# A change to a kernel

A Trainium2 kernel in raw Bass. Each change is traced through the code before it is run; then its result is given, and at the end why.

## The inputs

From the reference program:

~~~python
kernel_name = 'mk_flamingo_gated_d1_seqx_r8_4a3878'
~~~

The reference program's inputs, by name, type and shape:

~~~text
x: float32 [16, 128, 128]
ctx_1024: float32 [16, 128, 128]
g_xattn: float32 [1]
g_ffn: float32 [1]
L0_xattn_Wq: float32 [128, 128]
L0_xattn_bq: float32 [128]
L0_xattn_Wk: float32 [128, 128]
L0_xattn_bk: float32 [128]
L0_xattn_Wv: float32 [128, 128]
L0_xattn_bv: float32 [128]
L0_xattn_Wo: float32 [128, 128]
L0_xattn_bo: float32 [128]
L0_ffn_gate_w: float32 [128, 8]
L0_ffn_gate_b: float32 [8]
L0_ffn_w1: float32 [8, 128, 512]
L0_ffn_b1: float32 [8, 512]
L0_ffn_w2: float32 [8, 512, 128]
L0_ffn_b2: float32 [8, 128]
~~~

## The kernel

This version passes the check below. Parts that the changes do not touch are left out, as marked.

~~~python
import numpy as np
import concourse.bass as bass
from concourse import mybir
from contextlib import ExitStack
SEQS, QLEN, D = 16, 128, 128
HEADS, HD = 16, 8
EXPERTS, HID = 8, 512
TOKENS = SEQS * QLEN
P = 128
CHUNK = 4
CT = CHUNK * QLEN
CHUNKS = SEQS // CHUNK
PAIRS = HEADS // 2
TERMS = 6
SLOTS = 8
HALVES = 2
ROWS = 64
RING = 2
NPART = 3
VW = HD + 1
VZ = 2 * VW
HC = HID // P
CAP = TOKENS + P
TILES = TOKENS // P + EXPERTS - 1
XW = D + EXPERTS
RW = 144
SCALE_AT, SHIFT_AT, TOKEN_AT = XW, XW + 1, XW + 2
WROW = HID + HC * D + HC
WARM = 10
EPS = 1e-5
EXP_LEAST = -87.33654475
GROUP = CHUNK
GROUPS = SEQS // GROUP
EARLY = -(-((SEQS - GROUP) * QLEN - EXPERTS * (P - 1)) // P)
LATE = TILES - EARLY
FIRST_PACK = (("wk", D), ("bk", 1), ("wq", D), ("bq", 1), ("ident", P), ("bv", 1))
VALUE_PACK = (("wv", D),)
LATE_PACK = (("wo", D), ("wog", EXPERTS), ("gate_w", EXPERTS), ("centre", P), ("wo_rows", D), ("bo_col", 1),
             ("expert_no", EXPERTS), ("region", EXPERTS), ("upto", EXPERTS * EXPERTS), ("tiles_no", TILES),
             ("token_no", SEQS), ("row_no", 1), ("spare", RW))
HALF_PACK = (("identb", P), ("before", P))
ROW_PACK = (("bo", D), ("bog", EXPERTS), ("gate_b", EXPERTS), ("gates", 2))
TERM_PARTS = {"q": (0, 1, 2, 0, 1, 0), "k": (0, 0, 0, 1, 1, 2)}
def build(nc, io):
    fp32, bf16 = mybir.dt.float32, mybir.dt.bfloat16
    i32, u32 = mybir.dt.int32, mybir.dt.uint32
    ALU, ACT, AX = mybir.AluOpType, mybir.ActivationFunctionType, mybir.AxisListType
    ds = bass.ds
    rows_dram = nc.dram_tensor("rows_dram", [EXPERTS * CAP + P, RW], fp32, kind="Internal").ap()
    with ExitStack() as ctx:
        def sb(name, shape, dt=fp32):
            return ctx.enter_context(nc.sbuf_tensor(name, shape, dt))
        def sem(name):
            return ctx.enter_context(nc.semaphore(name))
# ... lines 55 to 57 left out
        def field(pack, fields, name, width=None):
            at = 0
            for n, w in fields:
                if n == name:
                    return packs[pack][:, at:at + (width or w)]
                at += w
# ... lines 64 to 69 left out
        identb, before = (field("half", HALF_PACK, n) for n, _ in HALF_PACK)
# ... lines 71 to 103 left out
        found = sb("found", E3, u32)
        chosenb = [sb(f"chosenb{g}", [P, GROUP + 1, EXPERTS], bf16) for g in range(GROUPS)]
        apart, lead, pickno, esum, erec, w_a, w_b, weight, place = (
            sb(n, [P, SEQS]) for n in ("apart", "lead", "pickno", "esum", "erec", "w_a", "w_b", "weight", "place"))
# ... lines 108 to 112 left out
        past = sb("past", [P, LATE, EXPERTS])
        tile_e, tile_r, tile_at, tile_end = (sb(n, [P, LATE]) for n in ("tile_e", "tile_r", "tile_at", "tile_end"))
        bases, limit, limit_step = sb("bases", [P, GROUPS, EXPERTS]), sb("limit", [P, EXPERTS + 1]), sb("limit_step", [P, EXPERTS])
        again, token = (sb(n, [P, TILES], i32) for n in ("again", "token"))
        past_limit = sb("past_limit", [P, LATE, EXPERTS])
        first_at = sb("first_at", [P, 1])
        tab = sb("tab", [1, 2 * TILES], i32)
        R, LOADS, FETCH = 6, 12, 4
        FLYING, HELD = 2, 3
        assert EARLY < R
        spaces = {n: stack[n][:, :, :, :].rearrange("p c g t -> p (c g t)").bitcast(fp32) for n in "qk"}
        used = {"q": 0, "k": 0}
        def take(n, place_):
            used[place_] += n
            assert used[place_] <= spaces[place_].shape[-1]
            return spaces[place_][:, used[place_] - n:used[place_]]
        wexp = sb("wexp", [P, EXPERTS, WROW])
        w1cur = [take(HID + HC, "q") for u in range(R)]
        rows = [take(RW, "q") for t in range(TILES)]
        scaled = [take(D, "q") for u in range(R)]
        rowsT = [take(P, "q") for u in range(R)]
        hidT = [take(HC * P, "k").rearrange("p (c t) -> p c t", c=HC) for u in range(R)]
        result = [take(D, "k") for t in range(TILES)]
        pairs = [ctx.enter_context(nc.psum_tensor(f"pair{i}", [P, 2 * CT], fp32)) for i in range(3)]
        act_bank, dve_bank = (ctx.enter_context(nc.psum_tensor(f"bank{i}", [P, CT], fp32)) for i in (6, 7))
        bank = [pair[:, k * CT:(k + 1) * CT] for pair in pairs for k in range(2)]
        bank += [act_bank[:, :], dve_bank[:, :]]
        pv_out = act_bank[:, 0:HALVES * P].rearrange("p (t q) -> p t q", t=HALVES)
        heads_turned = act_bank[:, 256:384]
        max_turned = act_bank[0:4 * PAIRS, 384:384 + P // 2].bitcast(bf16)
        pv_turned = dve_bank[:, 0:HALVES * P]
        projected = dve_bank[:, 256:256 + XW]
        gate_x = dve_bank[:, 392:392 + CHUNK * EXPERTS]
        ranks = dve_bank[:, 424:424 + (GROUP + 1) * EXPERTS].rearrange("p (t e) -> p t e", e=EXPERTS)
        s_first, s_wv, s_row, s_half, s_late, s_b2 = (
            sem(f"{n}_loaded") for n in ("first_pack", "value_pack", "row_pack", "half_pack", "late_pack", "b2_rows"))
        s_xin = [sem(f"x_{c}_loaded") for c in range(CHUNKS)]
        s_cin = [sem(f"ctx_{c}_loaded") for c in range(CHUNKS)]
        s_slots = [sem(f"other_slots_{c}_filled") for c in range(CHUNKS)]
        s_clear = {n: sem(f"{n}_stack_cleared") for n in "kq"}
        s_ones, s_vzero, s_azero = sem("ones_ready"), sem("v_columns_ready"), sem("act_bank_cleared")
        s_gates, s_spare = sem("gates_ready"), sem("spare_stored")
        s_veps, s_rstd, s_shift1 = sem("variance_plus_eps_ready"), sem("rstd_ready"), sem("row_shift_and_std_ready")
        s_xn = {e: sem(f"xn_ready_by_{e}") for e in ("act", "dve", "pool")}
        s_xt, s_xtc = sem("xn_transposed"), sem("xnT_ready")
        s_proj, s_high, s_rest, s_mid, s_low = (
            {n: sem(f"{n}_{what}") for n in "kq"} for what in ("projected", "high_ready", "rest_ready", "middle_ready", "low_ready"))
        s_stack = {n: [sem(f"{n}_stack_{c}_filled") for c in range(CHUNKS)] for n in "kq"}
        s_v, s_vc = sem("v_projected"), sem("v_ready")
        s_gwp, s_gwc, s_gox, s_wog = (sem(n) for n in ("gate_centred", "gwc_ready", "gate_products_ready", "wog_ready"))
        s_xgp, s_xg, s_xb = sem("x_gate_products_ready"), sem("x_gate_ready"), sem("x_plus_bias_ready")
        s_pool, s_chain = sem("pool_own_order"), sem("dve_own_order")
        s_s1, s_mx, s_nm, s_mt, s_mtc = (sem(n) for n in (
            "score_halves_ready", "maxima_halves_taken", "max_split", "max_transposed", "max_copied"))
        s_mrow = [sem(f"max_rows_stored_{u}") for u in range(4)]
        s_s2, s_exp, s_pv, s_ot, s_ott = (sem(n) for n in (
            "shifted_halves_ready", "probs_halves_ready", "pv_done", "pv_evacuated", "pv_transposed"))
        s_rs, s_norm, s_ht, s_htc, s_wo, s_x1 = (sem(n) for n in (
            "sums_inverted", "heads_normalised", "heads_transposed", "headsT_ready", "output_projected", "x1_ready"))
        s_st2, s_ag2, s_veps2, s_rstd2 = (sem(n) for n in ("x1_stats_ready", "x1_moments_ready", "x1_veps_ready", "x1_rstd_ready"))
        s_shift, s_gexp, s_oh, s_rank, s_routed = (sem(n) for n in (
            "gate_logits_shifted", "gate_exp_ready", "choice_ready", "ranks_ready", "row_places_ready"))
        s_scat, s_scat_last = [sem(f"first_rows_scattered_{u}") for u in range(FLYING)], sem("last_rows_scattered")
        s_base = sem("next_group_bases_ready")
        s_token = sem("tokens_found")
        s_again = sem("rows_read_again_marked")
        s_taba, s_tabb = sem("early_table_ready"), sem("late_table_ready")
        s_tile = [sem(f"tile_loaded_{u}") for u in range(LOADS)]
        s_out = [sem(f"results_stored_{u}") for u in range(FLYING)]
        s_xb2_early = sem("early_rows_with_b2_ready")
        s_wexp, s_b2g, s_w1 = sem("expert_weights_loaded"), sem("b2_gated"), sem("w1_in_place")
        s_z, s_tt, s_ttc, s_up, s_ra, s_rv, s_down, s_xb2, s_res = (sem(n) for n in (
            "rows_scaled", "rows_transposed", "rowsT_ready", "hidden_ready", "relu_by_act", "relu_by_dve",
            "expert_out_ready", "rows_with_b2_ready", "result_ready"))
        class Order:
            def __init__(self, eng, s):
                self.eng, self.sem, self.n, self.at = eng, s, 0, {}
            def after(self, ins):
                self.mark(ins, None)
                self.eng.wait_ge(self.sem, self.n)
            def mark(self, ins, what):
                self.n += 1
                ins.then_inc(self.sem, 1)
                self.at[what] = self.n
            def need(self, what):
                self.eng.wait_ge(self.sem, self.at[what])
        def wait(eng, s, value):
            if value > 0:
                eng.wait_ge(s, value)
        def chunk(c):
            return slice(c * CHUNK, (c + 1) * CHUNK)
        def tok(u):
            return slice(u * QLEN, (u + 1) * QLEN)
        def seq_of(n):
            return n // CHUNK, tok(n % CHUNK)
        ALL_STACK = 16 * TERMS
        LAG_MT, LAG_S2, LAG_PV, LAG_HT = 1, 3, 4, 5
        ACT_ROWS = 2
        FRONT_K, FRONT_Q, FRONT_G = {2: 2, 6: 3}, {3: 2, 7: 3}, {4: 2, 8: 3}
        ROUTE, PLACE = {9: 0, 13: 1}, {11: 0, 15: 1}
        def items(n):
            return [n - lag if 0 <= n - lag < SEQS else None for lag in (0, LAG_MT, LAG_S2, LAG_PV, LAG_HT)]
        def pair_uses():
            for n in range(SEQS):
                q, _, s, _, _ = items(n)
                for t in range(HALVES):
                    if s is not None:
                        yield "shifted", s, t
                    if q is not None:
                        yield "score", q, t
                if n in FRONT_K:
                    yield "k", FRONT_K[n], 0
                if n in FRONT_Q:
                    yield "q", FRONT_Q[n], 0
        uses = list(pair_uses())
        home = {use: k % 3 for k, use in enumerate(uses)}
        ahead = {use: uses[k - 3] if k >= 3 else ("start", k, 0) for k, use in enumerate(uses)}
        for k, s in enumerate(range(SEQS - LAG_S2, SEQS)):
            for t, last in enumerate((("score", SEQS - 1, 0), ("shifted", SEQS - LAG_S2 - 1, 1))):
                home["shifted", s, t] = home[last]
                ahead["shifted", s, t] = ("shifted", s - 1, t) if k else last
        spare_pair = home["score", SEQS - 1, 1]
        assert sorted({home["shifted", SEQS - 1, 0], home["shifted", SEQS - 1, 1], spare_pair}) == [0, 1, 2]
        late_turned, late_projected = bank[2 * spare_pair], bank[2 * spare_pair + 1][:, 0:XW]
        late_sums = bank[2 * home["shifted", SEQS - 1, 0]][:, 0:HALVES * P].rearrange("p (t q) -> p t q", t=HALVES)
# ... lines 238 to 242 left out
        def front_bank(n, c):
            if c < 2:
                return bank[{"k": (0, 3), "q": (2, 5)}[n][c]]
            return bank[2 * home[n, c, 0]]
        def turned_bank(c):
            return bank[(1, 4)[c]] if c < 2 else bank[2 * home["k", c, 0] + 1]
        def value_bank(c):
            return bank[6] if c < 2 else bank[2 * home["q", c, 0] + 1]
        def group(g):
            return slice(g * GROUP, (g + 1) * GROUP)
        def out_place(t):
            return bank[5 + (t - EARLY + 1) % 2][:, 0:D]
        block = ctx.enter_context(nc.Block())
        @block.sync
        def _(sp):
            def load_x(c):
                sp.dma_start(x[:, chunk(c), 0:D], io["x"][:, chunk(c), :]).then_inc(s_xin[c], 16)
            def load_ctx(c):
                sp.dma_start(ctxT[:, c * CT:(c + 1) * CT], io["ctxT"][:, c * CT:(c + 1) * CT]).then_inc(s_cin[c], 16)
            def slots(c):
                zeros = io["zeros"].to_broadcast([2 * HD, PAIRS * CT])
                for n, slot, source in (("k", 6, io["minus"]), ("k", 7, zeros), ("q", 6, zeros), ("q", 7, zeros)):
                    sp.dma_start(stack[n][slot:P:SLOTS, c].rearrange("r g t -> r (g t)"), source).then_inc(s_slots[c], 16)
# ... lines 266 to 275 left out
            def fill_lower(n, c):
                fill(n, c, 1)
                fill(n, c, 2)
# ... lines 279 to 292 left out
            def padding():
                sp.dma_start(b2g[:, :, :].rearrange("p e d -> p (e d)"), io["b2"].to_broadcast([P, EXPERTS * D])).then_inc(s_b2, 16)
                sp.wait_ge(s_late, 16)
                fronts = rows_dram[0:EXPERTS * CAP, :].rearrange("(e r) w -> r e w", r=CAP)[0:P]
                sp.dma_start(fronts, spare.unsqueeze(1).to_broadcast([P, EXPERTS, RW])).then_inc(s_spare, 16)
                sp.dma_start(rows_dram[EXPERTS * CAP:EXPERTS * CAP + P, :], spare).then_inc(s_spare, 16)
# ... lines 299 to 310 left out
            def first_row(t):
                return sp.value_load(tab[0:1, TILES + t:TILES + t + 1], min_val=0, max_val=EXPERTS * CAP)
            def load_tile(t, first):
                wait(sp, s_z, t - FETCH + 1)
                sp.dma_start(rows[t], rows_dram[ds(first, P), :]).then_inc(s_tile[t % LOADS], 16)
            sp.wait_ge(s_taba, 1)
            for u in range(FLYING):
                sp.wait_ge(s_scat[u], 16 * len(range(u, SEQS - GROUP, FLYING)))
            for t in range(EARLY):
                load_tile(t, first_row(t))
            sp.wait_ge(s_tabb, 1)
            held = [first_row(t) for t in range(EARLY, EARLY + HELD)]
            sp.wait_ge(s_spare, 32)
# ... lines 324 to 329 left out
        def _(pool):
            order = Order(pool, s_pool)
            G = nc.gpsimd
# ... lines 333 to 337 left out
            def powers(c):
                pool.wait_ge(s_veps, c + 1)
                G.tensor_tensor(rstd[:, chunk(c)], veps[:, chunk(c)], power[:, chunk(c)], ALU.pow).then_inc(s_rstd, 1)
                pool.wait_ge(s_rstd, c + 1)
                order.after(G.tensor_tensor(shift[:, chunk(c)], mv[:, chunk(c), 0], rstd[:, chunk(c)], ALU.mult))
                order.after(G.tensor_scalar(shift[:, chunk(c)], shift[:, chunk(c)], -1.0, 0.0, ALU.mult, ALU.add))
                G.tensor_tensor(std[:, chunk(c)], veps[:, chunk(c)], rstd[:, chunk(c)], ALU.mult).then_inc(s_shift1, 1)
            def normalise(c):
                wait(pool, s_xt, c - RING + 1)
                for b in range(CHUNK):
                    at = c * CHUNK + b
                    ins = G.tensor_scalar(xn[c % RING][:, b, :], x[:, at, 0:D], rstd[:, at:at + 1], shift[:, at:at + 1],
                                          ALU.mult, ALU.add)
                ins.then_inc(s_xn["pool"], 1)
            def lower_parts(n, c):
                pool.wait_ge(s_rest[n], c + 1)
                if c >= RING:
                    pool.wait_ge(s_stack[n][c - RING], ALL_STACK)
                order.after(G.tensor_copy(part[n][c % RING][:, 1, :], rest[n][c % RING][:, :]))
                G.tensor_tensor(part[n][c % RING][:, 2, :], rest[n][c % RING][:, :], part[n][c % RING][:, 1, :], ALU.subtract)\
                 .then_inc(s_low[n], 1)
# ... lines 359 to 366 left out
            def powers2(g):
                pool.wait_ge(s_veps2, g + 1)
                G.tensor_tensor(rstd2[:, group(g)], veps2[:, group(g)], power[:, group(g)], ALU.pow).then_inc(s_rstd2, 1)
            def scatter(seqs):
                for t in seqs:
                    pool.wait_ge(s_routed, t // GROUP + 1)
                    if t < SEQS - GROUP:
                        wait(pool, s_scat[t % FLYING], 16 * (t // FLYING))
                    pool.indirect_dma_start(rows_dram, bass.IndirectOffsetOnAxis(ap=rowpos[:, t:t + 1], axis=0),
                                            routed[:, t, :], None).then_inc(s_scat[t % FLYING] if t < SEQS - GROUP else s_scat_last, 16)
            def split_max(n):
                pool.wait_ge(s_mx, HALVES * (n + 1))
                wait(pool, s_mt, n - 1)
                order.after(G.tensor_copy(nmax[n % 2][:, :, 0, :], smax[n % 2][:, :, :]))
                G.tensor_tensor(nmax[n % 2][:, :, 1, :], smax[n % 2][:, :, :], nmax[n % 2][:, :, 0, :], ALU.subtract)\
                 .then_inc(s_nm, 1)
            def gate_b2():
                pool.wait_ge(s_b2, 16)
                G.tensor_scalar(b2g[:, :, :].rearrange("p e d -> p (e d)"), b2g[:, :, :].rearrange("p e d -> p (e d)"),
                                gates[:, 1:2], 0.0, ALU.mult, ALU.add).then_inc(s_b2g, 1)
# ... lines 387 to 432 left out
            def find_tokens(t):
                if t == EARLY:
                    pool.wait_ge(s_again, 1)
                pool.wait_ge(s_tile[t % LOADS], 16 * (t // LOADS + 1))
                G.tensor_tensor(token[:, t:t + 1], rows[t][:, TOKEN_AT:TOKEN_AT + 1].bitcast(i32), again[:, t:t + 1], ALU.add)\
                 .then_inc(s_token, 1)
            def add_b2(t):
                e = pool.value_load(tab[0:1, t:t + 1], min_val=0, max_val=EXPERTS - 1)
                pool.wait_ge(s_tile[t % LOADS], 16 * (t // LOADS + 1))
                G.tensor_tensor(result[t], rows[t][:, 0:D], b2g[:, ds(e, 1), :].rearrange("p a d -> p (a d)"), ALU.add)                 .then_inc(s_xb2_early, 1)
            pool.wait_ge(s_taba, 1)
            pool.wait_ge(s_b2g, 1)
            for t in range(EARLY):
# ... lines 446 to 456 left out
        def _(act):
            A = nc.scalar.activation
# ... lines 459 to 467 left out
            def high(n, c):
                act.wait_ge(s_proj[n], c + 1)
                if c >= RING:
                    act.wait_ge(s_stack[n][c - RING], ALL_STACK)
                A(part[n][c % RING][:, 0, :], front_bank(n, c), ACT.Identity, bias=bk if n == "k" else bq)\
                    .then_inc(s_high[n], 1)
            def middle(n):
                act.wait_ge(s_rest[n], 1)
                A(part[n][0][:, 1, :], rest[n][0][:, :], ACT.Copy).then_inc(s_mid[n], 1)
            def turn_out(c):
                act.wait_ge(s_xt, c + 1)
                wait(act, s_xg, c - RING + 1)
                A(xnT[c % RING][:, :], turned_bank(c), ACT.Copy).then_inc(s_xtc, 1)
            def values(c):
                act.wait_ge(s_v, c + 1)
                for r in range(2):
                    at = r * (VZ + VW)
                    ins = A(vall[:, chunk(c), :, at:at + HD].rearrange("p b j d -> p (b j) d"),
                            value_bank(c).rearrange("p (m r d) -> p m r d", r=2, d=HD)[:, :, r, :], ACT.Copy)
                ins.then_inc(s_vc, 1)
# ... lines 488 to 507 left out
            def exponent(s, t):
                if t == 0:
                    wait(act, s_pv, s - 1)
                act.wait_ge(s_s2, HALVES * s + t + 1)
                A(probs[s % 2][:, t].rearrange("p h g q -> p (h g q)"), pairs[home["shifted", s, t]][:, :], ACT.Exp,
                  scale=HD ** -0.5).then_inc(s_exp, 1)
            def gate_exp(g):
                act.wait_ge(s_shift, g + 1)
                A(escore[:, group(g), :], shifted[:, group(g), :], ACT.Exp).then_inc(s_gexp, 1)
            def copy_max(m, turned=max_turned):
                wait(act, s_mrow[m % 4], 16 * (m // 4))
                if m >= 2:
                    act.wait_ge(s_mrow[(m - 2) % 4], 16 * ((m - 2) // 4 + 1))
                A(nmaxT[m % 2][:, :], turned, ACT.Copy).then_inc(s_mtc, 1)
            def copy_sums(v, out=pv_out):
                wait(act, s_ott, v - 1)
                A(oT[v % 2][:, :, :], out, ACT.Copy).then_inc(s_ot, 1)
            def copy_heads(h, turned=heads_turned):
                wait(act, s_wo, h)
                A(headsT[:, :], turned, ACT.Identity, bias=bv).then_inc(s_htc, 1)
            for n in range(SEQS):
# ... lines 529 to 545 left out
                    act.wait_ge(s_mtc, m + 1)
                    act.dma_start(qst[6:P:32, c, :, u], nmaxT[m % 2][:, :]).then_inc(s_mrow[m % 4], 16)
                if n - 1 in ROUTE:
                    gate_exp(ROUTE[n - 1])
                if s is not None:
                    exponent(s, 1)
                if n in FRONT_K:
                    high("k", FRONT_K[n])
                    turn_out(FRONT_K[n])
                if n in FRONT_Q:
                    high("q", FRONT_Q[n])
                    values(FRONT_Q[n])
            exponent(13, 0)
            act.wait_ge(s_ht, 12)
            act.wait_ge(s_mt, 16)
            copy_max(15, late_max)
            copy_heads(11, late_heads)
            exponent(13, 1)
            act.wait_ge(s_pv, 13)
            copy_sums(12)
            exponent(14, 0)
            exponent(14, 1)
            act.wait_ge(s_pv, 14)
            copy_sums(13)
            exponent(15, 0)
            act.wait_ge(s_ht, 13)
            copy_heads(12, late_heads)
            exponent(15, 1)
            gate_exp(2)
            act.wait_ge(s_pv, 15)
            copy_sums(14)
            act.wait_ge(s_ht, 14)
            copy_heads(13, late_heads)
            act.wait_ge(s_pv, 16)
            copy_sums(15, late_sums)
            act.wait_ge(s_ht, 15)
            copy_heads(14, late_heads)
            act.wait_ge(s_ht, 16)
            copy_heads(15, last_heads)
            def copy_w1(t):
                e = act.value_load(tab[0:1, t:t + 1], min_val=0, max_val=EXPERTS - 1)
                A(w1cur[t % R], wexp[:, ds(e, 1), HC * D:WROW].rearrange("p a w -> p (a w)"), ACT.Copy).then_inc(s_w1, 1)
            def scale_rows(t):
                act.wait_ge(s_tile[t % LOADS], 16 * (t // LOADS + 1))
                wait(act, s_tt, t - R + 1)
                A(scaled[t % R], rows[t][:, 0:D], ACT.Identity, bias=rows[t][:, SHIFT_AT:SHIFT_AT + 1],
                  scale=rows[t][:, SCALE_AT:SCALE_AT + 1]).then_inc(s_z, 1)
            def turn_rows(t):
                act.wait_ge(s_tt, t + 1)
                wait(act, s_up, t - R + 1)
                A(rowsT[t % R], bank[0][:, 0:P], ACT.Copy).then_inc(s_ttc, 1)
            def relu(t):
                act.wait_ge(s_up, t + 1)
                wait(act, s_down, t - R + 1)
                for c in range(HC if t < EARLY else HC - 1):
                    ins = A(hidT[t % R][:, c, :], bank[1 + t % 2][:, c * P:(c + 1) * P], ACT.Relu,
                            bias=w1cur[t % R][:, HID + c:HID + c + 1])
                ins.then_inc(s_ra, 1)
            act.wait_ge(s_taba, 1)
            act.wait_ge(s_wexp, 16 * EXPERTS)
            for t in range(EARLY):
                copy_w1(t)
                if t == 2:
                    gate_exp(GROUPS - 1)
            scale_rows(0)
            for t in range(TILES + 1):
                if t + 1 < TILES and t + 1 != EARLY:
                    scale_rows(t + 1)
                if t < TILES:
                    turn_rows(t)
                if t > 0:
                    relu(t - 1)
                if t + 1 == EARLY:
                    scale_rows(t + 1)
        @block.vector
        def _(dve):
            order = Order(dve, s_chain)
            V = nc.vector
            V.memset(onesb[:, :], 1.0).then_inc(s_ones, 1)
            V.memset(qst[:, 0].rearrange("p g t -> p (g t)").bitcast(fp32), 0.0).then_inc(s_clear["q"], 1)
            for g in range(GROUPS):
                V.memset(chosenb[g][:, GROUP, :], 0.0)
            V.memset(done[:, EXPERTS:EXPERTS + 1], 0.0)
            V.memset(again[:, 0:EARLY], 0)
            V.memset(limit[:, EXPERTS:EXPERTS + 1], float(EXPERTS * CAP + P))
            V.memset(routed[:, :, SCALE_AT:RW], 0.0)
            def first_stats(c):
                dve.wait_ge(s_xin[c], 16)
                for b in range(c * CHUNK, (c + 1) * CHUNK):
                    ins = V.bn_stats(stats[:, b, :], x[:, b, 0:D])
                order.after(ins)
                for b in range(c * CHUNK, (c + 1) * CHUNK):
                    ins = V.bn_aggr(mv[:, b, :], stats[:, b, :])
                order.after(ins)
                V.tensor_scalar(veps[:, chunk(c)], mv[:, chunk(c), 1], EPS, None, ALU.add).then_inc(s_veps, 1)
            def take_rest(n, c):
                dve.wait_ge(s_high[n], c + 1)
                wait(dve, s_low[n], c - RING + 1)
                V.scalar_tensor_tensor(out=rest[n][c % RING][:, :], in0=front_bank(n, c), scalar=bk if n == "k" else bq,
                                       in1=part[n][c % RING][:, 0, :], op0=ALU.add, op1=ALU.subtract).then_inc(s_rest[n], 1)
            def low_part(n):
                dve.wait_ge(s_mid[n], 1)
                V.tensor_tensor(part[n][0][:, 2, :], rest[n][0][:, :], part[n][0][:, 1, :], ALU.subtract).then_inc(s_low[n], 1)
            def x_gate(c, where):
                V.tensor_tensor(x[:, chunk(c), D:XW], where.rearrange("p (t e) -> p t e", e=EXPERTS),
                                std[:, chunk(c)].unsqueeze(2).to_broadcast([P, CHUNK, EXPERTS]), ALU.mult).then_inc(s_xg, 1)
            first_stats(0)
            dve.wait_ge(s_rstd, 1)
            for b in range(CHUNK - 1):
                ins = V.tensor_scalar(xn[0][:, b, :], x[:, b, 0:D], mv[:, b, 0:1], rstd[:, b:b + 1], ALU.subtract, ALU.mult)
            ins.then_inc(s_xn["dve"], 1)
            take_rest("k", 0)
            first_stats(1)
            low_part("k")
            dve.wait_ge(s_gwp, 1)
            V.tensor_copy(gwc[:, :], bank[7][:, 0:EXPERTS]).then_inc(s_gwc, 1)
            take_rest("q", 0)
            low_part("q")
            take_rest("k", 1)
            first_stats(2)
            dve.wait_ge(s_late, 16)
            V.tensor_copy(routed[:, :, TOKEN_AT].bitcast(i32), token_no.bitcast(i32))
# ... lines 668 to 678 left out
            def by_head(out):
                return out.rearrange("p (j w) -> p j w", w=32)[:, :, 0:VZ].rearrange("p j (r d) -> p j r d", r=2)
# ... lines 681 to 687 left out
            def moments(j):
                dve.wait_ge(s_x1, j + 1)
                V.bn_stats(stats2[:, j, :], routed[:, j, 0:D]).then_inc(s_st2, 1)
            def gather_moments(j):
                dve.wait_ge(s_st2, j + 1)
                V.bn_aggr(mv2[:, j, :], stats2[:, j, :]).then_inc(s_ag2, 1)
            def second_veps(g):
                dve.wait_ge(s_ag2, GROUP * (g + 1))
                V.tensor_scalar(veps2[:, group(g)], mv2[:, group(g), 1], EPS, None, ALU.add).then_inc(s_veps2, 1)
            GE = [P, GROUP, EXPERTS]
            def wide(a):
                return a.unsqueeze(2).to_broadcast(GE)
            def all_rows(a):
                return a.unsqueeze(1).to_broadcast(GE)
            def scale_logits(g):
                dve.wait_ge(s_rstd2, g + 1)
                of = group(g)
                order.mark(V.tensor_tensor(logit[:, of, :], routed[:, of, D:XW], wide(rstd2[:, of]), ALU.mult), "logit")
            def bias_logits(g):
                of = group(g)
                order.need("logit")
                order.mark(V.tensor_tensor(logit[:, of, :], logit[:, of, :], all_rows(gate_b), ALU.add), "logit")
            def sort_logits(g):
                order.need("logit")
                for t in range(g * GROUP, (g + 1) * GROUP):
                    ins = V.max(top[:, t, :], logit[:, t, :])
                order.mark(ins, "top")
            def shift_logits(g):
                of = group(g)
                order.need("top")
                V.tensor_tensor(shifted[:, of, :], top[:, of, :], top[:, of, 0:1].to_broadcast(GE), ALU.subtract)\
                 .then_inc(s_shift, 1)
            def find_experts(g):
                order.need("top")
                for t in range(g * GROUP, (g + 1) * GROUP):
                    ins = V.max_index(found[:, t, :], top[:, t, :], logit[:, t, :])
                order.mark(ins, "found")
            def how_far_apart(g):
                of = group(g)
                order.need("found")
                order.mark(V.tensor_tensor(apart[:, of], found[:, of, 1], found[:, of, 0], ALU.subtract), "apart")
            def take_lead(g):
                of = group(g)
                dve.wait_ge(s_shift, g + 1)
                order.need("apart")
                order.mark(V.scalar_tensor_tensor(out=lead[:, of], in0=shifted[:, of, 1], scalar=EXP_LEAST, in1=apart[:, of],
                                                  op0=ALU.is_gt, op1=ALU.mult), "lead")
            def pick_later(g):
                of = group(g)
                order.need("lead")
                order.mark(V.scalar_tensor_tensor(out=pickno[:, of], in0=lead[:, of], scalar=0.0, in1=found[:, of, 0],
                                                  op0=ALU.max, op1=ALU.add), "pick")
            def mark_choice(g):
                order.need("pick")
                V.tensor_tensor(chosenb[g][:, 0:GROUP, :], all_rows(expert_no), wide(pickno[:, group(g)]), ALU.is_equal)\
                 .then_inc(s_oh, 1)
            def sum_scores(g):
                of = group(g)
                dve.wait_ge(s_gexp, g + 1)
                V.reduce_sum(esum[:, of], escore[:, of, :], axis=AX.X)
                V.scalar_tensor_tensor(out=w_a[:, of], in0=lead[:, of], scalar=0.0, in1=escore[:, of, 1],
                                       op0=ALU.is_gt, op1=ALU.mult)
                order.mark(V.scalar_tensor_tensor(out=w_b[:, of], in0=lead[:, of], scalar=0.0, in1=escore[:, of, 0],
                                                  op0=ALU.is_le, op1=ALU.mult), "sums")
            def invert_sums(g):
                of = group(g)
                order.need("sums")
                V.reciprocal(erec[:, of], esum[:, of])
                order.mark(V.tensor_tensor(weight[:, of], w_a[:, of], w_b[:, of], ALU.add), "weight")
            def weigh_rows(g):
                of = group(g)
                order.need("weight")
                order.mark(V.tensor_tensor(weight[:, of], weight[:, of], erec[:, of], ALU.mult), "weight")
            def scale_rows(g):
                of = group(g)
                order.need("weight")
                order.mark(V.tensor_tensor(routed[:, of, SCALE_AT], weight[:, of], rstd2[:, of], ALU.mult), "scale")
            def shift_rows(g):
                of = group(g)
                order.need("scale")
                V.scalar_tensor_tensor(out=routed[:, of, SHIFT_AT], in0=mv2[:, of, 0], scalar=-1.0, in1=routed[:, of, SCALE_AT],
                                       op0=ALU.mult, op1=ALU.mult)
            def base(g):
                return region if g == 0 else bases[:, g, :] if g < GROUPS else limit[:, 0:EXPERTS]
            def add_bases(g, ranks=ranks):
                of = group(g)
                order.mark(V.tensor_tensor(hit[:, of, :], ranks[:, 0:GROUP, :], all_rows(base(g)), ALU.add), "hit")
                V.tensor_tensor(base(g + 1), ranks[:, GROUP, :], base(g), ALU.add).then_inc(s_base, 1)
            def keep_chosen(g):
                of = group(g)
                order.need("hit")
                order.mark(V.tensor_tensor(hit[:, of, :], hit[:, of, :], chosenb[g][:, 0:GROUP, :], ALU.mult), "hit")
            def sum_places(g):
                of = group(g)
                order.need("hit")
                order.mark(V.reduce_sum(place[:, of], hit[:, of, :], axis=AX.X), "place")
            def round_places(g):
                of = group(g)
                order.need("place")
                V.tensor_copy(rowpos[:, of], place[:, of]).then_inc(s_routed, 1)
            E88 = [P, EXPERTS, EXPERTS]
            def find_ends(tiles, of_each):
                shape = [P, tiles, EXPERTS]
                order.after(V.tensor_tensor(tab8[:, :, :], upto, of_each.unsqueeze(1).to_broadcast(E88), ALU.mult))
                order.after(V.reduce_sum(ends[:, :], tab8[:, :, :], axis=AX.X))
                order.after(V.tensor_tensor(past[:, 0:tiles, :], ends[:, :].unsqueeze(1).to_broadcast(shape),
                                            tiles_no[:, 0:tiles].unsqueeze(2).to_broadcast(shape), ALU.is_le))
                order.after(V.reduce_sum(tile_e[:, 0:tiles], past[:, 0:tiles, :], axis=AX.X))
            def sum_steps(tiles):
                shape = [P, tiles, EXPERTS]
                V.tensor_tensor(past_limit[:, :, :], past[:, :, :], limit_step[:, :].unsqueeze(1).to_broadcast(shape), ALU.mult)
                order.after(V.tensor_tensor(past[:, 0:tiles, :], past[:, 0:tiles, :],
                                            adjust[:, :].unsqueeze(1).to_broadcast(shape), ALU.mult))
                order.after(V.reduce_sum(tile_r[:, 0:tiles], past[:, 0:tiles, :], axis=AX.X))
            E5 = [P, EARLY, EXPERTS]
            early_past_ends = past[:, 0:EARLY, :]
            def count_early():
                dve.wait_ge(s_base, GROUPS - 1)
                order.mark(V.tensor_tensor(count_i[:, :], base(GROUPS - 1), region, ALU.subtract), "count")
            def whole_tiles():
                order.need("count")
                order.mark(V.tensor_scalar(count_i[:, :], count_i[:, :], 7, None, ALU.arith_shift_right), "count")
            def keep_whole():
                order.need("count")
                order.mark(V.tensor_copy(full[:, :], count_i[:, :]), "full")
            def strip_by_whole():
                order.need("full")
                order.mark(V.tensor_scalar(adjust[:, :], full[:, :], -float(P), float(CAP), ALU.mult, ALU.add), "adjust")
            def whole_up_to():
                order.mark(V.tensor_tensor(tab8[:, :, :], upto, full[:, :].unsqueeze(1).to_broadcast(E88), ALU.mult), "tab8")
            def early_ends():
                order.need("tab8")
                order.mark(V.reduce_sum(ends[:, :], tab8[:, :, :], axis=AX.X), "ends")
            def early_past():
                order.need("ends")
                order.mark(V.tensor_tensor(early_past_ends, ends[:, :].unsqueeze(1).to_broadcast(E5),
                                           tiles_no[:, 0:EARLY].unsqueeze(2).to_broadcast(E5), ALU.is_le), "past")
            def early_expert():
                order.need("past")
                order.mark(V.reduce_sum(tile_e[:, 0:EARLY], early_past_ends, axis=AX.X), "early_expert")
            def early_steps():
                order.need("early_expert")
                order.mark(V.tensor_tensor(early_past_ends, early_past_ends, adjust[:, :].unsqueeze(1).to_broadcast(E5), ALU.mult),
                           "steps")
            def early_experts_out():
                V.tensor_scalar(tab[:, 0:EARLY], tile_e[0:1, 0:EARLY], float(EXPERTS - 1), None, ALU.min)
            def early_rows():
                order.need("steps")
                order.mark(V.reduce_sum(tile_r[:, 0:EARLY], early_past_ends, axis=AX.X), "early_rows")
            def early_starts():
                order.mark(V.tensor_scalar(tile_at[:, 0:EARLY], tiles_no[:, 0:EARLY], float(P), float(P), ALU.mult, ALU.add),
                           "early_starts")
            def early_rows_out():
                order.need("early_rows")
                order.need("early_starts")
                V.tensor_tensor(tab[:, TILES:TILES + EARLY], tile_at[0:1, 0:EARLY], tile_r[0:1, 0:EARLY], ALU.add).then_inc(s_taba, 1)
            def early_done():
                order.after(V.tensor_tensor(behind[:, :], full[:, :], ends[:, :], ALU.subtract))
                order.after(V.tensor_scalar(behind[:, :], behind[:, :], float(EARLY), 0.0, ALU.add, ALU.max))
                order.after(V.tensor_tensor(done[:, 0:EXPERTS], behind[:, :], full[:, :], ALU.min))
                order.after(V.tensor_tensor(behind[:, :], done[:, 1:EXPERTS + 1], done[:, 0:EXPERTS], ALU.subtract))
                V.tensor_scalar(first_at[:, :], done[:, 0:1], float(P), float(P), ALU.mult, ALU.add)
            def late_table():
                dve.wait_ge(s_base, GROUPS)
                V.tensor_tensor(limit_step[:, :], limit[:, 1:EXPERTS + 1], limit[:, 0:EXPERTS], ALU.subtract)
                order.after(V.scalar_tensor_tensor(out=count_i[:, :], in0=limit[:, 0:EXPERTS], scalar=float(P - 1), in1=region,
                                                   op0=ALU.add, op1=ALU.subtract))
                order.after(V.tensor_scalar(count_i[:, :], count_i[:, :], 7, None, ALU.arith_shift_right))
                order.after(V.tensor_copy(left[:, :], count_i[:, :]))
                order.after(V.tensor_tensor(left[:, :], left[:, :], done[:, 0:EXPERTS], ALU.subtract))
                order.after(V.tensor_tensor(adjust[:, :], behind[:, :], left[:, :], ALU.subtract))
                order.after(V.tensor_scalar(adjust[:, :], adjust[:, :], float(P), float(CAP), ALU.mult, ALU.add))
                find_ends(LATE, left[:, :])
                sum_steps(LATE)
                order.after(V.tensor_scalar(tile_at[:, :], tiles_no[:, 0:LATE], float(P), first_at[:, 0:1], ALU.mult, ALU.add))
                order.after(V.tensor_tensor(tile_r[:, :], tile_at[:, :], tile_r[:, :], ALU.add))
                order.after(V.reduce_sum(tile_end[:, :], past_limit[:, :, :], axis=AX.X))
                order.after(V.tensor_scalar(tile_end[:, :], tile_end[:, :], limit[:, 0:1], -float(P), ALU.add, ALU.add))
                V.tensor_scalar(tab[:, EARLY:TILES], tile_e[0:1, :], float(EXPERTS - 1), None, ALU.min)
                V.tensor_tensor(tab[:, TILES + EARLY:2 * TILES], tile_r[0:1, :], tile_end[0:1, :], ALU.min).then_inc(s_tabb, 1)
                order.after(V.tensor_tensor(tile_at[:, :], tile_r[:, :], tile_end[:, :], ALU.subtract))
                V.tensor_scalar(again[:, EARLY:TILES], tile_at[:, :], row_no, float(TOKENS), ALU.is_gt, ALU.mult).then_inc(s_again, 1)
            def weighted_heads(v, out=pv_turned):
                turned = by_head(out)
                wait(dve, s_norm, v - 1)
                V.reciprocal(rsum[v % 2][:, :, :], turned[:, :, :, HD]).then_inc(s_rs, 1)
                dve.wait_ge(s_rs, v + 1)
                wait(dve, s_ht, v - 1)
                V.tensor_tensor(heads_out[v % 2][:, :, :, :], turned[:, :, :, 0:HD],
                                rsum[v % 2][:, :, :].unsqueeze(3).to_broadcast([P, PAIRS, 2, HD]), ALU.mult).then_inc(s_norm, 1)
            def add_x(h, projected=projected):
                dve.wait_ge(s_xb, h // CHUNK + 1)
                V.scalar_tensor_tensor(out=routed[:, h, 0:XW], in0=projected, scalar=gates[:, 0:1], in1=x[:, h, :],
                                       op0=ALU.mult, op1=ALU.add).then_inc(s_x1, 1)
            for n in range(SEQS):
                q, m, s, v, h = items(n)
                g0, g1, g2, g3 = (ROUTE.get(n - k) for k in range(4))
                j = n - LAG_HT - 1
                if g0 is not None:
                    moments(j)
                    gather_moments(j)
                    second_veps(g0)
                maxima(q, 0)
                if g1 is not None:
                    shift_logits(g1)
                    find_experts(g1)
                if g2 is not None:
                    pick_later(g2)
                if g3 is not None:
                    keep_chosen(g3)
                    scale_rows(g3)
                if j >= 0 and g0 is None:
                    moments(j)
                if g2 is not None:
                    mark_choice(g2)
                if g3 is not None:
                    sum_places(g3)
                    shift_rows(g3)
                maxima(q, 1)
# ... lines 907 to 945 left out
                    take_lead(g1)
                if g2 is not None:
                    add_bases(g2)
                    weigh_rows(g2)
            dve.wait_ge(s_ott, 12)
            dve.wait_ge(s_wo, 11)
            dve.wait_ge(s_rank, 2)
            weighted_heads(11)
            add_x(10)
            weigh_rows(1)
            add_bases(1)
            moments(10)
            scale_rows(1)
            keep_chosen(1)
            gather_moments(10)
            shift_rows(1)
            sum_places(1)
            round_places(1)
            dve.wait_ge(s_wo, 12)
            add_x(11, late_projected)
            moments(11)
            gather_moments(11)
            second_veps(2)
            dve.wait_ge(s_ott, 13)
            weighted_heads(12)
            scale_logits(2)
            bias_logits(2)
            sort_logits(2)
            shift_logits(2)
            find_experts(2)
            how_far_apart(2)
            take_lead(2)
            pick_later(2)
            mark_choice(2)
            dve.wait_ge(s_ott, 14)
            weighted_heads(13)
            dve.wait_ge(s_wo, 13)
            add_x(12, late_projected)
            dve.wait_ge(s_rank, 3)
            add_bases(2, late_ranks)
            sum_scores(2)
            keep_chosen(2)
            invert_sums(2)
            sum_places(2)
            weigh_rows(2)
            moments(12)
            scale_rows(2)
            gather_moments(12)
            shift_rows(2)
            round_places(2)
            dve.wait_ge(s_ott, 15)
            weighted_heads(14)
            dve.wait_ge(s_ott, 16)
            weighted_heads(15, last_turned)
            dve.wait_ge(s_wo, 14)
            add_x(13, late_projected)
            moments(13)
            gather_moments(13)
            dve.wait_ge(s_wo, 15)
            add_x(14, last_projected)
            moments(14)
            gather_moments(14)
            dve.wait_ge(s_wo, 16)
            add_x(15, late_projected)
            moments(SEQS - 1)
            gather_moments(SEQS - 1)
            second_veps(GROUPS - 1)
            count_early()
            whole_tiles()
            keep_whole()
            strip_by_whole()
            whole_up_to()
            early_ends()
            scale_logits(GROUPS - 1)
            early_past()
            bias_logits(GROUPS - 1)
            early_expert()
            sort_logits(GROUPS - 1)
            early_steps()
            shift_logits(GROUPS - 1)
            early_experts_out()
            find_experts(GROUPS - 1)
            early_rows()
            early_starts()
            how_far_apart(GROUPS - 1)
            early_rows_out()
            take_lead(GROUPS - 1)
            pick_later(GROUPS - 1)
            mark_choice(GROUPS - 1)
            sum_scores(GROUPS - 1)
            invert_sums(GROUPS - 1)
            weigh_rows(GROUPS - 1)
            scale_rows(GROUPS - 1)
            dve.wait_ge(s_rank, GROUPS)
            add_bases(GROUPS - 1)
            shift_rows(GROUPS - 1)
            keep_chosen(GROUPS - 1)
            sum_places(GROUPS - 1)
            round_places(GROUPS - 1)
            early_done()
            late_table()
            def expert_of(t):
                return dve.value_load(tab[0:1, t:t + 1], min_val=0, max_val=EXPERTS - 1)
            def copy_w1(t, e):
                wait(dve, s_up, t - R + 1)
                wait(dve, s_ra, t - R + 1)
                V.tensor_copy(w1cur[t % R], wexp[:, ds(e, 1), HC * D:WROW].rearrange("p a w -> p (a w)")).then_inc(s_w1, 1)
            def add_b2(t, e):
                dve.wait_ge(s_b2g, 1)
                dve.wait_ge(s_tile[t % LOADS], 16 * (t // LOADS + 1))
                V.tensor_tensor(result[t], rows[t][:, 0:D], b2g[:, ds(e, 1), :].rearrange("p a d -> p (a d)"), ALU.add)\
                 .then_inc(s_xb2, 1)
            def relu(t):
                dve.wait_ge(s_up, t + 1)
                dve.wait_ge(s_w1, t + 1)
                c = HC - 1
                V.tensor_scalar(hidT[t % R][:, c, :], bank[3 + t % 2][:, 0:P], w1cur[t % R][:, HID + c:HID + c + 1], 0.0,
                                ALU.add, ALU.max).then_inc(s_rv, 1)
            def add_out(t):
                dve.wait_ge(s_down, t + 1)
                if t < EARLY:
                    dve.wait_ge(s_xb2_early, t + 1)
                else:
                    dve.wait_ge(s_xb2, t - EARLY + 1)
                V.scalar_tensor_tensor(out=result[t], in0=out_place(t), scalar=gates[:, 1:2], in1=result[t],
                                       op0=ALU.mult, op1=ALU.add).then_inc(s_res, 1)
            dve.wait_ge(s_tabb, 1)
            dve.wait_ge(s_w1, EARLY)
            AHEAD = 2
            for t in range(2):
                add_out(t)
            first_late = [(t, expert_of(t)) for t in range(EARLY, EARLY + AHEAD)]
            for t, e in first_late:
                copy_w1(t, e)
            for t in range(2, EARLY):
                add_out(t)
            for t, e in first_late:
                add_b2(t, e)
            for t in range(EARLY + AHEAD, TILES + 3):
                if EARLY <= t - 2 < TILES:
                    relu(t - 2)
                if EARLY <= t - 3 < TILES:
                    add_out(t - 3)
                if t < TILES:
                    e = expert_of(t)
                    copy_w1(t, e)
                    add_b2(t, e)
        @block.tensor
        def _(pe):
            M, T = nc.tensor.matmul, nc.tensor.transpose
            def project_k(c):
                pe.wait_ge(s_cin[c], 16)
                M(front_bank("k", c), wk, ctxT[:, c * CT:(c + 1) * CT], start=True, stop=True).then_inc(s_proj["k"], 1)
            def turn_x(c):
                for t in range(CHUNK):
                    ins = T(turned_bank(c)[:, t * P:(t + 1) * P], xn[c % RING][:, t, :], ident)
                ins.then_inc(s_xt, 1)
            def project_q(c):
                pe.wait_ge(s_xtc, c + 1)
                M(front_bank("q", c), wq, xnT[c % RING][:, :], start=True, stop=True).then_inc(s_proj["q"], 1)
            def project_v(c):
                for b in range(CHUNK):
                    at = c * CHUNK + b
                    ins = M(value_bank(c)[:, b * D:(b + 1) * D], ctxT[:, at * QLEN:(at + 1) * QLEN], wv, start=True, stop=True)
                ins.then_inc(s_v, 1)
            def gate_of_x(c, where):
                for b in range(CHUNK):
                    ins = M(where[:, b * EXPERTS:(b + 1) * EXPERTS], xnT[c % RING][:, tok(b)], gate_w, start=True, stop=True)
                return ins
            def keep_warm(times, where=bank[5]):
                for k in range(times):
                    M(where, onesb[:, :], onesb[:, 0:1].to_broadcast([P, CT]), start=True, stop=True)
# ... lines 1118 to 1140 left out
            def rows64(hp):
                return slice(ROWS * hp, ROWS * (hp + 1))
# ... lines 1143 to 1203 left out
            def turn_max(m, out=max_turned):
                pe.wait_ge(s_nm, m + 1)
                T(out, nmax[m % 2][:, :, :, :].rearrange("p h s g -> p (h s g)"), identb).then_inc(s_mt, 1)
            def turn_heads(h, out=heads_turned):
                pe.wait_ge(s_norm, h + 1)
                T(out, heads_out[h % 2][:, :, :, :].rearrange("p j r d -> p (j r d)"), ident).then_inc(s_ht, 1)
            def turn_sums(v, out=pv_turned):
                pe.wait_ge(s_ot, v + 1)
                for half in range(HALVES):
                    ins = T(out[:, half * P:(half + 1) * P], oT[v % 2][:, half, :], ident)
                ins.then_inc(s_ott, 1)
            def project_out(h, out=projected):
                pe.wait_ge(s_htc, h + 1)
                M(out, headsT[:, :], wox, start=True, stop=True).then_inc(s_wo, 1)
# ... lines 1218 to 1309 left out
            keep_warm(8, bank[2 * home["shifted", SEQS - 1, 0]])
            rank(GROUPS - 1)
            pe.wait_ge(s_wexp, 16 * EXPERTS)
            def turn_rows(t):
                pe.wait_ge(s_z, t + 1)
                wait(pe, s_ttc, t)
                T(bank[0][:, 0:P], scaled[t % R], ident).then_inc(s_tt, 1)
# ... lines 1317 to 1325 left out
            def down(t):
                if t == EARLY:
                    pe.wait_ge(s_tabb, 1)
                e = pe.value_load(tab[0:1, t:t + 1], min_val=0, max_val=EXPERTS - 1)
                wait(pe, s_res, t - 1)
                if t >= EARLY:
# ... lines 1332 to 1344 left out
def kernel(x, ctx_1024, g_xattn, g_ffn, L0_xattn_Wq, L0_xattn_bq, L0_xattn_Wk, L0_xattn_bk, L0_xattn_Wv, L0_xattn_bv,
# ... lines 1346 to 1353 left out
    def by_parity(w):
        return w.reshape(PAIRS, 2, HD, -1).transpose(1, 2, 0, 3).reshape(D, -1)
# ... lines 1356 to 1360 left out
    values = {
# ... lines 1362 to 1368 left out
        "expert_no": np.tile(e.astype(f), (P, 1)), "region": np.tile((e * CAP + P).astype(f), (P, 1)),
        "upto": np.tile((e[None, :] <= e[:, None]).astype(f).reshape(1, -1), (P, 1)),
        "tiles_no": np.tile(np.arange(TILES, dtype=f), (P, 1)),
# ... lines 1372 to 1384 left out
    for name, v in arrays.items():
        v = np.ascontiguousarray(v)
        feed[f"in_{name}"] = v
        io[name] = nc.dram_tensor(f"in_{name}", v.shape, mybir.dt.from_np(v.dtype), kind="ExternalInput").ap()
    io["out"] = nc.dram_tensor("out", [TOKENS, D], mybir.dt.float32, kind="ExternalOutput").ap()
# ... lines 1390 to 1393 left out
~~~

## The check

Each version is built for the chip and then run in the instruction-level simulator with its race detector on. The run must end, and the outputs must be finite and agree with the reference within bounds. A version can fail by a data race, a semaphore race, a deadlock, NaN or inf, wrong values, a read of memory that it has not written, or a refusal by the build. The simulator fills memory that was never written with NaN and refuses most reads of bytes that still belong to an earlier tile.

## Change 1, to the kernel above

~~~diff
--- before.py
+++ after.py
@@ -176,7 +176,7 @@
         s_base = sem("next_group_bases_ready")
         s_token = sem("tokens_found")
         s_again = sem("rows_read_again_marked")
-        s_taba, s_tabb = sem("early_table_ready"), sem("late_table_ready")
+        s_early_e, s_taba, s_tabb = (sem(n) for n in ("early_experts_ready", "early_table_ready", "late_table_ready"))
         s_tile = [sem(f"tile_loaded_{u}") for u in range(LOADS)]
         s_out = [sem(f"results_stored_{u}") for u in range(FLYING)]
         s_xb2_early = sem("early_rows_with_b2_ready")
@@ -601,12 +601,11 @@
                     ins = A(hidT[t % R][:, c, :], bank[1 + t % 2][:, c * P:(c + 1) * P], ACT.Relu,
                             bias=w1cur[t % R][:, HID + c:HID + c + 1])
                 ins.then_inc(s_ra, 1)
-            act.wait_ge(s_taba, 1)
+            gate_exp(GROUPS - 1)
+            act.wait_ge(s_early_e, 1)
             act.wait_ge(s_wexp, 16 * EXPERTS)
             for t in range(EARLY):
                 copy_w1(t)
-                if t == 2:
-                    gate_exp(GROUPS - 1)
             scale_rows(0)
             for t in range(TILES + 1):
                 if t + 1 < TILES and t + 1 != EARLY:
@@ -830,7 +829,7 @@
                 order.mark(V.tensor_tensor(early_past_ends, early_past_ends, adjust[:, :].unsqueeze(1).to_broadcast(E5), ALU.mult),
                            "steps")
             def early_experts_out():
-                V.tensor_scalar(tab[:, 0:EARLY], tile_e[0:1, 0:EARLY], float(EXPERTS - 1), None, ALU.min)
+                V.tensor_scalar(tab[:, 0:EARLY], tile_e[0:1, 0:EARLY], float(EXPERTS - 1), None, ALU.min).then_inc(s_early_e, 1)
             def early_rows():
                 order.need("steps")
                 order.mark(V.reduce_sum(tile_r[:, 0:EARLY], early_past_ends, axis=AX.X), "early_rows")
@@ -1001,17 +1000,17 @@
             add_x(13, late_projected)
             moments(13)
             gather_moments(13)
+            count_early()
             dve.wait_ge(s_wo, 15)
             add_x(14, last_projected)
             moments(14)
             gather_moments(14)
+            whole_tiles()
             dve.wait_ge(s_wo, 16)
             add_x(15, late_projected)
             moments(SEQS - 1)
             gather_moments(SEQS - 1)
             second_veps(GROUPS - 1)
-            count_early()
-            whole_tiles()
             keep_whole()
             strip_by_whole()
             whole_up_to()
@@ -1021,9 +1020,9 @@
             bias_logits(GROUPS - 1)
             early_expert()
             sort_logits(GROUPS - 1)
+            early_experts_out()
+            shift_logits(GROUPS - 1)
             early_steps()
-            shift_logits(GROUPS - 1)
-            early_experts_out()
             find_experts(GROUPS - 1)
             early_rows()
             early_starts()
@@ -1034,13 +1033,13 @@
             mark_choice(GROUPS - 1)
             sum_scores(GROUPS - 1)
             invert_sums(GROUPS - 1)
-            weigh_rows(GROUPS - 1)
-            scale_rows(GROUPS - 1)
             dve.wait_ge(s_rank, GROUPS)
             add_bases(GROUPS - 1)
+            weigh_rows(GROUPS - 1)
+            keep_chosen(GROUPS - 1)
+            scale_rows(GROUPS - 1)
+            sum_places(GROUPS - 1)
             shift_rows(GROUPS - 1)
-            keep_chosen(GROUPS - 1)
-            sum_places(GROUPS - 1)
             round_places(GROUPS - 1)
             early_done()
             late_table()
~~~

### Trace

1. The hunks in order.
 - Semaphores: `s_early_e` is added beside `s_taba, s_tabb`.
 - Activation queue: `act.wait_ge(s_taba, 1)` becomes `act.wait_ge(s_early_e, 1)`, and `gate_exp(GROUPS - 1)` moves ahead of it, out of the `t == 2` branch (touches `shifted`, `escore`, `s_gexp`).
 - `early_experts_out` gains an increment of `s_early_e` (touches `tab[:, 0:EARLY]`, `tile_e`).
 - Vector tail: `count_early` and `whole_tiles` move up (`count_i`, `bases`, `region`).
 - Vector tail: `early_experts_out`, then `shift_logits`, now precede `early_steps`.
 - Vector tail: `weigh_rows`, `scale_rows`, `shift_rows`, `keep_chosen` and `sum_places` of group 3 are interleaved after `add_bases`.

2. Semaphore budget: the printed declarations total about 126, and one more gives 127. The Trainium skill's architecture overview gives 256 per NeuronCore. The new name is created before the block and has one increment in the whole program, so its wait for 1 has one possible source.

3. Does the earlier `gate_exp(3)` block a producer? It waits `s_shift >= 4`. Vector reaches `shift_logits(3)` after `add_x(15)`, which needs `s_wo >= 16`. That follows `s_htc` 16 from `copy_heads(15, last_heads)`, already issued on the Activation queue. `scale_logits(3)` needs `s_rstd2 >= 4`, from the pool's `powers2`, fed by `second_veps(3)`. Nothing printed on that path needs `s_gexp` 4 or `s_w1`. `sum_scores(3)` needs `s_gexp` 4 and now receives it sooner. No cycle appears.

4. What went with the Activation wait on `s_taba`? `copy_w1(t)` for t = 0..EARLY-1 reads `tab[0:1, t:t+1]`, columns written only by `early_experts_out`, whose completion now raises `s_early_e`. The row starts at `TILES + t` are not read on that queue. Overlaying `w1cur` on the q stack still comes after `add_x(15)` and the heads chain of sequence 15. The consumer side is ordered, provided the producer wrote the right values.

5. `count_early` moved up: `dve.wait_ge(s_base, GROUPS - 1)` asks for 3. `add_bases(0)`, `(1)` and `(2)` have all been issued earlier on this queue, so 3 arrives and `bases[:, 3, :]` is complete. `whole_tiles` has `order.need("count")`, then marks "count" again, and `keep_whole` needs that second mark. `moments` and `add_x` in between do not touch `count_i`. This closes.

6. Does `early_experts_out` still have its input? Take the `order` count as N after `scale_logits(3)` marks "logit".
 - `early_past`: need "ends", mark "past" = N+1.
 - `bias_logits(3)`: need "logit" (N), mark "logit" = N+2.
 - `early_expert`: need "past" (N+1), `V.reduce_sum(tile_e[:, 0:EARLY], early_past_ends, ...)`, mark "early_expert" = N+3.
 - `sort_logits(3)`: need "logit", value N+2, then four `V.max`, mark "top" = N+4.
 - `early_experts_out`: `V.tensor_scalar(tab[:, 0:EARLY], tile_e[0:1, 0:EARLY], ...)`, with no `order.need` in its body.

 The last wait before the read is therefore for N+2, one short of the N+3 that signals `tile_e` complete.

7. Could another wait supply N+3? Formerly `early_steps` stood ahead with `order.need("early_expert")`, and `shift_logits` with need "top" (N+4). Both now follow the read. `sort_logits` does not help, since "logit" was marked before `early_expert`. No other semaphore is waited on between the reduction and the read.

8. Do the four intervening `V.max` instructions order it? The Trainium skill's VectorE page says the DRAIN is not a data-visibility fence and a same-engine read after write wants a semaphore. It also reports that one intervening Vector operation removed the measured staleness. That is an observation of chip values; nothing in the semaphore graph connects the reduction's write with the `tensor_scalar` read. `take_lead` waits `s_shift` explicitly even with `find_experts` between, the same discipline. The race on `tile_e[0:1, 0:EARLY]` stands.

9. The group 3 tail, briefly. `invert_sums` marks "weight"; `weigh_rows` needs it and marks anew; `scale_rows` needs that mark. `keep_chosen` needs "hit", `sum_places` needs the renewed "hit", `shift_rows` needs "scale" and `round_places` needs "place". Each read keeps its wait. `early_steps` still needs "early_expert" before overwriting `past`.

10. Partly hidden bodies (`rank`, `down`, `maxima`) do not stand between `early_expert` and `early_experts_out`. The semaphore budget, the Activation queue and the group 3 tail close. The one fault is the unordered read of `tile_e` on Vector, present in program order on every run. The forecast is that the race detector reports a data race there, before any wrong expert number would matter.

Verdict before the run: it fails with a data race (chance of passing: 5 in 100).

### Result

The version failed with a data race.

~~~text
RaceCondition: Single-core race (core 0)
READ(tile_e) without proper synchronization with prior op WRITE(tile_e) which is DVE instruction #277, but this READ is only synchronized with DVE instructions through #276.
Prior Instruction I-2254 : DVE TensorReduce wait:S[dve_own_order]>=58 out=[dt.float32@tile_e_set:[[18, 128], [1, 5]]] in=[dt.float32@past_set:[[144, 128], [8, 5], [1, 8]]] op=AluOpType.add axis=AxisListType.X  update:S[dve_own_order]++1
Current Instruction I-2260 : DVE TensorScalarPtr out=[dt.int32@tab_set:[[46, 1], [1, 5]]] in=[dt.float32@tile_e_set:[[18, 1], [1, 5]], 7] op0=AluOpType.min reverse0=False op1=AluOpType.bypass reverse1=False apply_transpose=False is_tensor_scalar_addr=False is_scalar_tensor_tensor=False is_tensor_tensor_scan=False negate_second_output=False  update:S[early_experts_ready]++1
~~~

## Trying a fix

Step 6 found it: the reduction waiting for `dve_own_order` 58 (N+1) is #277, signalling 60 (N+3); the last wait, 59, reaches only `bias_logits`, #276. I-2260 reads `tile_e` after that. `early_experts_out` must itself need "early_expert", which keeps its new place.

~~~diff
--- before.py
+++ after.py
@@ -830,4 +830,5 @@
                            "steps")
             def early_experts_out():
+                order.need("early_expert")
                 V.tensor_scalar(tab[:, 0:EARLY], tile_e[0:1, 0:EARLY], float(EXPERTS - 1), None, ALU.min).then_inc(s_early_e, 1)
             def early_rows():
~~~

The added wait for 60 covers #277 before `tile_e` is read. `sort_logits` has already issued increment 61, but the passing version had `early_steps` wait for 60 at this same point, so no new semaphore race is expected. No cycle arises: the reduction was issued earlier. `shift_rows(3)` directly before `round_places(3)` matches group 2's passing order. What remains is a hidden use of `s_taba` ordering in the left-out tensor code. Chance of passing: 92 in 100.

The patched version passed the check.

The run confirms the cause: `order.need("early_expert")` before the `tile_e` read is all that the change lacked, though the patched version was not run on a chip. It cures the fault with a real wait and keeps every part of the change. The Vector queue now holds at that read until the reduction is done. The earlier `gate_exp` and the interleaved group 3 tail were run only as parts of the whole change, so the pass does not test either alone.

## Why change 1 failed

The deciding rule comes from the message: program order on the Vector engine does not order a write with a later read. Before the change, the waits in `early_steps` and `shift_logits` protected the read. As measured on trn2 by the Trainium skill's VectorE page, one intervening Vector operation removes the staleness. Four `V.max` stand between here, so likely only the checker objects; not run on a chip.

The trace in hindsight. The forecast of a data race was right; steps 6 and 7 decided it.

Recounted: the printed semaphores total 126, and 127 after the change; the `add_bases` calls that bring `s_base` to 3 are issued before `count_early`; `EARLY` is 5, as in the message's access patterns.

The pass of the patched version settles, for the check and for the change as a whole, the doubts about the early `gate_exp(GROUPS - 1)`, the `s_early_e` wait, the moved `count_early` and the group 3 tail. Step 3 rested partly on left-out lines: the calls of `powers2` and `project_out` for the last group are not printed. So did the count in step 5: at `n` = 15 `g2` is 1, and a left-out line must keep the loop from the `add_bases(1)` that the tail issues. The fault itself lies wholly in printed lines.

To carry over. When same-engine instructions are reordered under a counting semaphore, recount, for each reader that moved or that lost a wait ahead of it, the highest value waited for before it against its producer's mark. A wait on another semaphore that covers the producer serves as well. A reader with no wait of its own may have relied on a neighbour's.
